# A change to a kernel

A Trainium2 kernel in Tile. Each change is traced through the code before it is run; then its result is given, and at the end why.

## The inputs

From the reference program:

~~~python
kernel_name = 'mk_seq_postln_d1_jaxref_r8_93a8d7'
~~~

The reference program's inputs, by name, type and shape:

~~~text
L0_attn_hidden_states: float32 [2, 512, 512]
L0_attn_Wq: float32 [512, 4096]
L0_attn_bq: float32 [4096]
L0_attn_Wk: float32 [512, 1024]
L0_attn_bk: float32 [1024]
L0_attn_Wv: float32 [512, 1024]
L0_attn_bv: float32 [1024]
L0_attn_Wo: float32 [4096, 512]
L0_attn_bo: float32 [512]
L0_ffn_W_base: float32 [512, 512]
L0_ffn_b_base: float32 [512]
L0_ffn_lora_A: float32 [16, 8, 512]
L0_ffn_lora_B: float32 [16, 512, 8]
L0_ffn_router_W: float32 [16, 512]
L0_ffn_router_b: float32 [16]
L0_ffn_domain_prior: float32 [16]
L0_ffn_active: int32 [4]
~~~

## The kernel

This version passes the check below.

~~~python
from contextlib import ExitStack
import concourse.bass as bass
import concourse.tile as tile
from concourse import mybir
from concourse.bass import ds, ts
from concourse.masks import make_identity
from concourse._compat import with_exitstack
F32 = mybir.dt.float32
I32 = mybir.dt.int32
AF = mybir.ActivationFunctionType
ALU = mybir.AluOpType
AX = mybir.AxisListType
P = 128
H = 32
G = 8
R = H // G
D = 128
HALF = D // 2
THETA = 10000.0
MASKED = -3.0e38
LN_EPS = 1e-5
PRIOR_EPS = 1e-12
SCALING = 2.0
@with_exitstack
def postln_layer_kernel(
    ctx: ExitStack,
    tc: tile.TileContext,
    x: bass.AP,
    Wq: bass.AP,
    bq: bass.AP,
    Wk: bass.AP,
    bk: bass.AP,
    Wv: bass.AP,
    bv: bass.AP,
    Wo: bass.AP,
    bo: bass.AP,
    W_base: bass.AP,
    b_base: bass.AP,
    lora_A: bass.AP,
    lora_B: bass.AP,
    router_W: bass.AP,
    router_b: bass.AP,
    domain_prior: bass.AP,
    active: bass.AP,
    rope: bass.AP,
    out: bass.AP,
):
    nc = tc.nc
    B, S, HID = x.shape
    NT = B * S // P
    TPB = S // P
    KC = HID // P
    E_TOT, RK, _ = lora_A.shape
    O = W_base.shape[0]
    OC = O // P
    EA = active.shape[0]
    EAR = EA * RK
    NU = G * B
    BJ = O // P
    BLK = 32
    QB = P // BLK
    UNIT = S // BLK
    VG = 2
    VN = VG * D
    SCALE = 1.0 / float(D) ** 0.5
    MIXED = NU - 2 * B
    units = [divmod(u, B) for u in range(MIXED)] + [(g, b) for b in range(B) for g in range(G - 2, G)]
    sets = list(range(G - 2)) + [g for b in range(B) for g in range(G - 2, G)]
    NSETS = len(sets)
    def unit(u):
        return units[u]
    def set_of(u):
        return u // B if u < MIXED else MIXED // B + u - MIXED
    def set_units(n):
        return [u for u in range(NU) if set_of(u) == n]
    xf = x.flatten_outer_dims()
    outf = out.flatten_outer_dims()
    const = ctx.enter_context(tc.tile_pool(name="const", bufs=1))
    wow = ctx.enter_context(tc.tile_pool(name="wow", bufs=2))
    work = ctx.enter_context(tc.tile_pool(name="work", bufs=2))
    small = ctx.enter_context(tc.tile_pool(name="small", bufs=8))
    ps_q = ctx.enter_context(tc.tile_pool(name="ps_q", bufs=1, space=bass.MemoryType.PSUM))
    ps_k = ctx.enter_context(tc.tile_pool(name="ps_k", bufs=1, space=bass.MemoryType.PSUM))
    ps_sc = ctx.enter_context(tc.tile_pool(name="ps_sc", bufs=2, space=bass.MemoryType.PSUM))
    ps_ctx = ctx.enter_context(tc.tile_pool(name="ps_ctx", bufs=1, space=bass.MemoryType.PSUM))
    ps_wo = ctx.enter_context(tc.tile_pool(name="ps_wo", bufs=1, space=bass.MemoryType.PSUM))
    dram = ctx.enter_context(tc.tile_pool(name="dram", bufs=2, space=bass.MemoryType.DRAM))
    x_sb = const.tile([P, NT, HID], F32, name="x_sb")
    rope_sb = const.tile([P, 2, S], F32, name="rope_sb")
    bqkT = const.tile([P, H + G], F32, name="bqkT")
    arT = const.tile([P, KC, EAR + EA], F32, name="arT")
    bmT = const.tile([EAR + 1, O], F32, name="bmT")
    lp_bc = const.tile([P, EA], F32, name="lp_bc")
    ident = const.tile([P, P], F32, name="ident")
    maskw = const.tile([P, S], F32, name="maskw")
    eps_sb = const.tile([P, 1], F32, name="eps_sb")
    zt = [const.tile([P, QB, TPB - 1 + par, QB, BLK], F32, name=f"zt_{par}") for par in range(2)]
    proj_stack = ExitStack()
    proj = proj_stack.enter_context(tc.tile_pool(name="proj", bufs=1))
    wts = proj_stack.enter_context(tc.tile_pool(name="wts", bufs=2))
    xT = proj.tile([P, KC, B * S], F32, name="xT")
    xs = proj.tile([P, B, 4, KC // 2, S // 2], F32, name="xs")
    setup_stack = ExitStack()
    setup = setup_stack.enter_context(tc.tile_pool(name="setup", bufs=1))
    wqk = {}
    wos = {}
    wvs = {}
    def load_k(g):
        wk_g = wts.tile([P, KC, D], F32, tag="wk_g", name=f"wk_{g}")
        nc.sync.dma_start(out=wk_g, in_=Wk[:, ts(g, D)].rearrange("(c p) n -> p c n", p=P))
        wqk["k", g] = wk_g
    def load_q(n, k):
        wq_g = wts.tile([P, KC, 2 * D], F32, tag="wq_g", name=f"wq_{n}_{k}", bufs=3)
        lo = (sets[n] * R + 2 * k) * D
        nc.sync.dma_start(out=wq_g, in_=Wq[:, lo : lo + 2 * D].rearrange("(c p) n -> p c n", p=P))
        wqk["q", n, k] = wq_g
    def load_wo(n):
        wo_g = wow.tile([P, R, HID], F32, tag="wo_g", name=f"wo_{n}")
        nc.sync.dma_start(out=wo_g, in_=Wo[ts(sets[n], R * D), :].rearrange("(r p) n -> p r n", p=P))
        wos[n] = wo_g
    def load_wv(gg):
        wv_g = wts.tile([P, KC, VN], F32, tag="wv_g", name=f"wv_{gg}", bufs=1)
        nc.sync.dma_start(out=wv_g, in_=Wv[:, ts(gg, VN)].rearrange("(c p) n -> p c n", p=P))
        bv_g = wts.tile([P, VN], F32, tag="bv_g", name=f"bv_{gg}")
        nc.sync.dma_start(out=bv_g, in_=bv[ts(gg, VN)].partition_broadcast(P))
        wvs[gg] = wv_g, bv_g
    def load_x(t, n):
        nc.sync.dma_start(
            out=x_sb[:, t : t + n, :], in_=xf[t * P : (t + n) * P, :].rearrange("(t p) n -> p t n", p=P))
    make_identity(nc, ident)
    nc.gpsimd.memset(maskw, 0.0)
    tri = setup.tile([P, QB, BLK], F32, name="tri")
    nc.gpsimd.memset(tri, 0.0)
    nc.gpsimd.affine_select(
        out=tri, in_=tri, pattern=[[-BLK, QB], [-1, BLK]], compare_op=ALU.is_ge,
        fill=MASKED, base=0, channel_multiplier=1,
    )
    for r in range(QB):
        nc.gpsimd.tensor_copy(maskw[ts(r, BLK), S - BLK :], tri[ts(r, BLK), r, :])
    nc.gpsimd.memset(eps_sb, LN_EPS)
    for z in zt:
        nc.gpsimd.memset(z, 0.0)
    bqk = setup.tile([H + G, D], F32, name="bqk")
    nc.scalar.dma_start(out=bqk[:H, :], in_=bq.rearrange("(h d) -> h d", d=D))
    nc.scalar.dma_start(out=bqk[H:, :], in_=bk.rearrange("(h d) -> h d", d=D))
    for t in range(TPB):
        load_x(t, 1)
    load_k(0)
    load_q(0, 0)
    nc.sync.dma_start(out=rope_sb, in_=rope[:, 2:4, :])
    load_q(0, 1)
    load_wv(0)
    load_x(TPB, 2)
    load_x(TPB + 2, 2)
    load_k(1)
    bo_bc = setup.tile([P, HID], F32, name="bo_bc")
    nc.sync.dma_start(out=bo_bc, in_=bo.partition_broadcast(P))
    nc.sync.dma_start(out=bmT[EAR : EAR + 1, :], in_=b_base.rearrange("(a n) -> a n", a=1))
    load_q(1, 0)
    load_wo(0)
    act_e = setup.tile([EA, 1], I32, name="act_e")
    act_er = setup.tile([EAR, 1], I32, name="act_er")
    act_p = setup.tile([P, EA], I32, name="act_p")
    act2 = active.rearrange("(a o) -> a o", o=1)
    nc.gpsimd.dma_start(out=act_e, in_=act2)
    for a in range(EA):
        nc.gpsimd.dma_start(out=act_er[ts(a, RK), :], in_=active[a : a + 1].partition_broadcast(RK))
    nc.gpsimd.dma_start(out=act_p, in_=active.partition_broadcast(P))
    lane = setup.tile([P, 1], I32, name="lane")
    nc.gpsimd.iota(lane, pattern=[[0, 1]], base=0, channel_multiplier=1)
    a_act = setup.tile([EAR, HID], F32, name="a_act")
    r_act = setup.tile([EA, HID], F32, name="r_act")
    rb_act = setup.tile([EA, 1], F32, name="rb_act")
    pr_act = setup.tile([EA, 1], F32, name="pr_act")
    b_act = setup.tile([P, EA, BJ * RK], F32, name="b_act")
    def gather_experts():
        def non_negative(idx, n, m, name):
            lift = setup.tile([n, m], I32, name=f"lift_{name}")
            nc.vector.tensor_scalar(lift, idx, 0.0, float(E_TOT), ALU.is_lt, ALU.mult)
            full = setup.tile([n, m], I32, name=f"full_{name}")
            nc.vector.tensor_tensor(full, idx, lift, ALU.add)
            return full
        full_e = non_negative(act_e, EA, 1, "e")
        full_er = non_negative(act_er, EAR, 1, "er")
        full_p = non_negative(act_p, P, EA, "p")
        rank = setup.tile([EAR, 1], I32, name="rank")
        nc.vector.tensor_single_scalar(rank, lane[:EAR, :], RK - 1, op=ALU.bitwise_and)
        idx_a = setup.tile([EAR, 1], I32, name="idx_a")
        row_a = setup.tile([EAR, 1], I32, name="row_a")
        nc.vector.tensor_scalar(row_a, full_er, float(RK), None, ALU.mult)
        nc.vector.tensor_tensor(idx_a, row_a, rank, ALU.add)
        row_b = setup.tile([P, EA], I32, name="row_b")
        nc.vector.tensor_scalar(row_b, full_p, float(P), None, ALU.mult)
        idx_b = setup.tile([P, EA], I32, name="idx_b")
        nc.vector.tensor_tensor(idx_b, row_b, lane.to_broadcast([P, EA]), ALU.add)
        def gather(dst, src, idx):
            nc.gpsimd.indirect_dma_start(
                out=dst, out_offset=None, in_=src,
                in_offset=bass.IndirectOffsetOnAxis(ap=idx, axis=0),
            )
        gather(a_act, lora_A.rearrange("e r n -> (e r) n"), idx_a)
        gather(r_act, router_W, full_e)
        gather(rb_act, router_b.rearrange("(e o) -> e o", o=1), full_e)
        gather(pr_act, domain_prior.rearrange("(e o) -> e o", o=1), full_e)
        for a in range(EA):
            gather(b_act[:, a, :], lora_B.rearrange("e (p j) r -> (e p) (j r)", j=BJ), idx_b[:, a : a + 1])
    def transpose_token_tile(dst, src, pool, tag, copy):
        tp = pool.tile([P, KC, P], F32, tag=tag, name="tp")
        for c in range(KC):
            nc.tensor.transpose(tp[:, c, :], src[:, ts(c, P)], ident)
        copy(dst, tp)
    b_jar = setup.tile([P, BJ, EA, RK], F32, name="b_jar")
    def lora_weights(step):
        if step == 0:
            ta = ps_wo.tile([P, KC, EAR], F32, tag="wx", name="ta")
            for c in range(KC):
                nc.tensor.transpose(ta[:, c, :], a_act[:, ts(c, P)], ident[:EAR, :EAR])
            nc.vector.tensor_copy(arT[:, :, :EAR], ta)
            nc.vector.tensor_copy(b_jar, b_act.rearrange("p a (j r) -> p j a r", r=RK))
        elif step == 1:
            tr = ps_wo.tile([P, KC, EA], F32, tag="wx", name="tr")
            for c in range(KC):
                nc.tensor.transpose(tr[:, c, :], r_act[:, ts(c, P)], ident[:EA, :EA])
            nc.vector.tensor_copy(arT[:, :, EAR:], tr)
        else:
            tbm = ps_wo.tile([EAR, BJ, P], F32, tag="wx", name="tbm")
            for j in range(BJ):
                nc.tensor.transpose(tbm[:, j, :], b_jar[:, j, :, :].rearrange("p a r -> p (a r)"), ident)
            nc.vector.tensor_copy(bmT[:EAR, :].rearrange("k (p j) -> k j p", j=BJ), tbm)
    pr = {}
    def prior_weights(step):
        if step == 0:
            pr_eps = setup.tile([EA, 1], F32, name="pr_eps")
            nc.vector.tensor_scalar(pr_eps, pr_act, PRIOR_EPS, None, ALU.add)
            pr["lp"] = setup.tile([EA, 1], F32, name="lp")
            nc.scalar.activation(pr["lp"], pr_eps, AF.Ln)
        elif step == 1:
            lpb = setup.tile([EA, 1], F32, name="lpb")
            nc.vector.tensor_tensor(lpb, pr["lp"], rb_act, ALU.add)
            ones = setup.tile([EA, P], F32, name="ones")
            nc.vector.memset(ones, 1.0)
            pr["rep"] = setup.tile([EA, P], F32, name="lp_rep")
            nc.vector.tensor_scalar(pr["rep"], ones, lpb, None, ALU.mult)
        else:
            pl = ps_wo.tile([P, EA], F32, tag="wx", name="pl")
            nc.tensor.matmul(pl, lhsT=pr["rep"], rhs=ident[:EA, :EA], start=True, stop=True)
            nc.vector.tensor_copy(lp_bc, pl)
    kT = {}
    qT = {}
    v_sb = {}
    ropes = {}
    psq = {}
    sc = {}
    nmax = {}
    ptile = {}
    rden = {}
    db = {}
    pT = {}
    psc = {}
    ctxT = {}
    pwo = {}
    parts = [(u, i) for u in range(NU) for i in ((2, 3, 0, 1) if u == NU - 1 else range(TPB))]
    def v_mm(gg, t, c, pool, tag):
        if c == 0:
            psq["v", gg, t] = pool.tile([P, VN], F32, tag=tag, name="pv")
        nc.tensor.matmul(
            psq["v", gg, t], lhsT=xT[:, c, ts(t, P)], rhs=wvs[gg][0][:, c, :], start=(c == 0), stop=(c == KC - 1))
    def v_out(gg, t):
        v_sb[gg, t] = work.tile([P, VN], F32, tag="v", name=f"v_{gg}_{t}", bufs=11)
        nc.vector.tensor_tensor(v_sb[gg, t], psq["v", gg, t], wvs[gg][1], ALU.add)
    in_psum = set()
    def proj_mm(key, pool, tag, wt, cols, b, c):
        if c == 0:
            psq[key] = pool.tile([P, S], F32, tag=tag, name="pp")
            in_psum.add(key)
        nc.tensor.matmul(
            psq[key], lhsT=wt[:, c, cols], rhs=xT[:, c, ts(b, S)], start=(c == 0), stop=(c == KC - 1))
    def rope_step(key, bias_col, part, dst):
        q = psq[key]
        lo, hi = slice(0, HALF), slice(HALF, P)
        b_ap = bqkT[:, bias_col : bias_col + 1]
        if part == 0:
            ropes[key] = proj.tile([P, S], F32, tag="t2", name="t2", bufs=2)
        t2 = ropes[key]
        if part == 0:
            nc.vector.scalar_tensor_tensor(
                t2[lo, :], q[hi, :], b_ap[hi, :], rope_sb[hi, 1, :], ALU.add, ALU.mult)
        elif part == 1:
            nc.vector.scalar_tensor_tensor(
                t2[hi, :], q[lo, :], b_ap[lo, :], rope_sb[lo, 1, :], ALU.add, ALU.mult)
        else:
            t1 = proj.tile([P, S], F32, tag="raw0", name="t1", bufs=2) if key in in_psum else q
            nc.vector.scalar_tensor_tensor(t1, q, b_ap, rope_sb[:, 0, :], ALU.add, ALU.mult)
            nc.gpsimd.tensor_tensor(
                dst, t1[:].rearrange("p (n s) -> p n s", s=BLK), t2[:].rearrange("p (n s) -> p n s", s=BLK), ALU.add)
    def k_mm(u, c):
        g, b = unit(u)
        proj_mm(("k", u), ps_k, "k", wqk["k", g], slice(0, D), b, c)
    def k_rope(u, part):
        if part == 0:
            kT[u] = work.tile([P, UNIT, BLK], F32, tag="kT", name=f"kT_{u}")
        rope_step(("k", u), H + unit(u)[0], part, kT[u])
    def q_mm(u, r, c, pool, tag):
        g, b = unit(u)
        proj_mm(("q", u, r), pool, tag, wqk["q", set_of(u), r // 2], ts(r % 2, D), b, c)
    CH = KC // 2
    TH = S // 2
    ws = {}
    halves = {}
    def x_sums(b, step):
        b11, b12, b21, b22 = (
            xT[:, CH * k : CH * (k + 1), b * S + a * TH : b * S + (a + 1) * TH] for k in range(2) for a in range(2))
        t1, t2, t3, t4 = (xs[:, b, k] for k in range(4))
        nc.vector.tensor_tensor(
            *((t1, b12, b11), (t2, b22, t1), (t3, b22, b12), (t4, b21, t2))[step], ALU.subtract)
    def w_block(n, k, head, c_half):
        return wqk["q", n, k][:, CH * c_half : CH * (c_half + 1), ts(head, D)]
    def strassen_sums(engine, a11, a12, a21, a22, s1, s2, s4):
        engine.tensor_tensor(s1, a21, a22, ALU.add)
        engine.tensor_tensor(s2, s1, a11, ALU.subtract)
        engine.tensor_tensor(s4, a12, s2, ALU.subtract)
        engine.tensor_tensor(a21, a11, a21, ALU.subtract)
    def w_sums(n, k):
        w = ws[n, k] = proj.tile([P, 3, CH, D], F32, tag=f"ws{k}", name=f"ws_{n}_{k}")
        strassen_sums(
            nc.gpsimd, *(w_block(n, k, h, c) for h in range(2) for c in range(2)), *(w[:, m] for m in range(3)))
    def product(ps, wt, xt, start):
        for c in range(CH):
            nc.tensor.matmul(
                ps, lhsT=wt[:, c, :], rhs=xt[:, c, :], start=start and c == 0, stop=c == CH - 1,
                skip_group_check=True)
    def q_products(u, k, step):
        n, b = set_of(u), unit(u)[1]
        key = u, k
        w = ws[n, k]
        x1, x2 = (xT[:, CH * c : CH * (c + 1), ts(b, S)] for c in range(2))
        if step == 1:
            halves[key] = {"qx": ps_q.tile([P, TH], F32, tag="qx", name="qx")}
            product(halves[key]["qx"], w_block(n, k, 0, 0), x1[:, :, :TH], True)
        elif step == 2:
            halves[key]["qy"] = ps_q.tile([P, TH], F32, tag="qy", name="qy")
            product(halves[key]["qy"], w_block(n, k, 0, 1), x2[:, :, :TH], True)
        elif step == 6:
            product(halves[key]["qx"], w[:, 1], xs[:, b, 1], False)
        elif step == 5:
            product(halves[key]["qy"], w[:, 0], xs[:, b, 0], True)
        elif step == 7:
            product(halves[key]["qx"], w_block(n, k, 1, 0), xs[:, b, 2], False)
        elif step == 4:
            product(halves[key]["qx"], w_block(n, k, 1, 1), xs[:, b, 3], False)
        else:
            product(halves[key]["qy"], w[:, 2], x2[:, :, TH:], False)
    def q_copy(u, k, name):
        if name == "c21":
            nc.scalar.copy(psq["q", u, 2 * k + 1][:, :TH], halves[u, k]["qx"])
            return
        part = halves[u, k][name] = proj.tile([P, TH], F32, tag=name, name=name)
        nc.scalar.copy(part, halves[u, k]["qx"])
    def q_sum(u, k, step):
        key = u, k
        z = halves[key]
        if step == 0:
            psq["q", u, 2 * k] = proj.tile([P, S], F32, tag="raw0", name="q0", bufs=2)
            nc.vector.tensor_tensor(psq["q", u, 2 * k][:, :TH], z["qy"], z["p1"], ALU.add)
        elif step == 2:
            psq["q", u, 2 * k + 1] = proj.tile([P, S], F32, tag="raw1", name="q1")
            nc.vector.tensor_tensor(psq["q", u, 2 * k + 1][:, TH:], z["qy"], z["u3"], ALU.add)
        else:
            nc.vector.tensor_tensor(psq["q", u, 2 * k][:, TH:], z["qy"], z["u2"], ALU.add)
    def q_rope(u, r, part):
        if u not in qT:
            qT[u] = work.tile([P, UNIT, R, BLK], F32, tag="qT", name=f"qT_{u}")
        rope_step(("q", u, r), unit(u)[0] * R + r, part, qT[u][:, :, r, :])
    def width(s):
        p, n = divmod(s, QB)
        return p, n, (parts[p][1] * QB + n + 1) * BLK
    def score(s):
        p, n, w = width(s)
        u, i = parts[p]
        sc[s] = ps_sc.tile([P, S], F32, tag="sc", name="sc")
        nc.tensor.matmul(
            sc[s][:, :w], lhsT=qT[u][:, i * QB + n].rearrange("p r s -> p (r s)"),
            rhs=kT[u][:].rearrange("p n s -> p (n s)")[:, :w], start=True, stop=True)
    def masked_max(s):
        w = width(s)[2]
        nmax[s] = small.tile([P, 1], F32, tag="nmax", name="nmax")
        nc.vector.tensor_tensor_reduce(
            sc[s][:, :w], sc[s][:, :w], maskw[:, S - w :], -SCALE, -MASKED, ALU.add, ALU.min, nmax[s])
    def exponentials(s):
        w = width(s)[2]
        ptile[s] = work.tile([P, S], F32, tag="p", name=f"p_{s}", bufs=4)
        rden[s] = small.tile([P, 1], F32, tag="den", name="den")
        nc.scalar.activation(
            ptile[s][:, :w], sc[s][:, :w], AF.Exp, bias=nmax[s], scale=-1.0, accum_out=rden[s])
    def reciprocals(s):
        nc.vector.reciprocal(rden[s], rden[s])
    def normalise(s):
        w = width(s)[2]
        nc.scalar.activation(ptile[s][:, :w], ptile[s][:, :w], AF.Copy, scale=rden[s])
    def blocks_transposed(s):
        p, n, w = width(s)
        i = parts[p][1]
        z, last = zt[i % 2], TPB - 2 + i % 2
        if i:
            nc.vector.transpose(
                z[:, :, last - i : last, n, :].rearrange("p q j s -> p j q s"), ptile[s][:, : i * P])
        nc.vector.transpose(z[:, : n + 1, last, n, :], ptile[s][:, i * P : w])
    def blocks_out(p):
        i = parts[p][1]
        z, last = zt[i % 2], TPB - 2 + i % 2
        db[p] = dram.tile([QB, BLK, R, (i + 1) * P], F32, tag=f"db{i}", name=f"db_{p}")
        for r in range(R):
            nc.sync.dma_start(
                out=db[p][:, :, r, :].rearrange("q t x -> t q x"),
                in_=z[ts(r, BLK), :, last - i : last + 1].rearrange("t q j n s -> t q (j n s)"))
    def blocks_in(p):
        i = parts[p][1]
        pT[p] = work.tile([P, R, (TPB - 1 + i % 2) * P], F32, tag=f"pT{i % 2}", name=f"pT_{p}", bufs=1)
        nc.sync.dma_start(out=pT[p][:, :, : (i + 1) * P], in_=db[p][:].rearrange("q t r x -> (q t) r x"))
    def weigh(p, j):
        u, i = parts[p]
        g, b = unit(u)
        if j == 0:
            psc[p] = ps_ctx.tile([P, R, P], F32, tag="ctx", name="pc")
        nc.tensor.matmul(
            psc[p], lhsT=v_sb[g // VG, b * TPB + j][:, ts(g % VG, D)], rhs=pT[p][:, :, ts(j, P)],
            start=(j == 0), stop=(j == i))
    def context_out(p):
        ctxT[p] = work.tile([P, R, P], F32, tag="ctxT", name=f"ctxT_{p}", bufs=3)
        nc.scalar.copy(ctxT[p], psc[p])
    NHALF = HID // 2
    wt = {}
    cs = {}
    pw = {}
    def wo_block(n, c_half, n_half):
        return wos[n][:, CH * c_half : CH * (c_half + 1), ts(n_half, NHALF)]
    def wo_sums(n, step):
        if step == 0:
            wt[n] = wow.tile([P, 3, CH, NHALF], F32, tag="wt", name=f"wt_{n}", bufs=1)
        t1, t2, t4 = (wt[n][:, m] for m in range(3))
        b11, b12, b21, b22 = (wo_block(n, c_half, n_half) for c_half in range(2) for n_half in range(2))
        nc.vector.tensor_tensor(
            *((t1, b12, b11), (t2, b22, t1), (b12, b22, b12), (t4, b21, t2))[step], ALU.subtract)
    def ctx_block(k, head, c_half):
        return ctxT[2 * k + head][:, CH * c_half : CH * (c_half + 1), :]
    def ctx_sums(k):
        c = cs[k] = work.tile([P, 3, CH, P], F32, tag="cs", name=f"cs_{k}", bufs=1)
        strassen_sums(
            nc.gpsimd, *(ctx_block(k, h, c_half) for h in range(2) for c_half in range(2)), *(c[:, n] for n in range(3)))
    def wo_products(k, step):
        n = set_of(parts[2 * k][0])
        if step == 0:
            pw[k, "x"] = ps_wo.tile([P, NHALF], F32, tag="wx", name="wx")
            product(pw[k, "x"], ctx_block(k, 0, 0), wo_block(n, 0, 0), True)
        elif step == 1:
            pw[k, "y"] = ps_wo.tile([P, NHALF], F32, tag="wy", name="wy")
            product(pw[k, "y"], ctx_block(k, 0, 1), wo_block(n, 1, 0), True)
        elif step == 2:
            product(pw[k, "x"], cs[k][:, 1], wt[n][:, 1], False)
        elif step == 3:
            product(pw[k, "y"], cs[k][:, 0], wt[n][:, 0], True)
        elif step == 4:
            product(pw[k, "x"], ctx_block(k, 1, 0), wo_block(n, 0, 1), False)
        elif step == 6:
            product(pw[k, "x"], ctx_block(k, 1, 1), wt[n][:, 2], False)
        elif step == 7:
            product(pw[k, "y"], cs[k][:, 2], wo_block(n, 1, 1), False)
    def wo_add(k, bank, head, n_half):
        u, i = parts[2 * k + head]
        into = x_sb[:, unit(u)[1] * TPB + i, ts(n_half, NHALF)]
        nc.vector.tensor_tensor(into, pw[k, bank], into, ALU.add)
    def wo_adds(k, step):
        for bank, head, n_half in {
            1: (("x", 0, 0),), 2: (("y", 0, 0),), 3: (("x", 0, 1),), 4: (("y", 1, 1),),
            5: (("x", 1, 1),), 7: (("x", 1, 0),), 8: (("y", 0, 1),),
        }.get(step, ()):
            wo_add(k, bank, head, n_half)
    def wo_mm(p, r):
        u, i = parts[p]
        if r == 0:
            pwo[p] = ps_wo.tile([P, HID], F32, tag=("wx", "wy")[p % 2], name="po")
        nc.tensor.matmul(
            pwo[p], lhsT=ctxT[p][:, r, :], rhs=wos[set_of(u)][:, r, :], start=(r == 0), stop=(r == R - 1))
    def wo_out(p):
        u, i = parts[p]
        t = unit(u)[1] * TPB + i
        nc.vector.tensor_tensor(x_sb[:, t, :], pwo[p], x_sb[:, t, :], ALU.add)
    class Norm:
        def __init__(self, pool, n, name):
            self.mv = pool.tile([P, n, 2], F32, name=f"mv_{name}")
            self.rstd = pool.tile([P, n], F32, name=f"rstd_{name}")
            self.pool = pool
        def stats(self, i, src):
            st = self.pool.tile([P, 6], F32, tag="st", name="st", bufs=2)
            nc.vector.bn_stats(st, src)
            nc.vector.bn_aggr(self.mv[:, i, :], st)
        def root(self, lo, hi):
            nc.scalar.activation(self.rstd[:, lo:hi], self.mv[:, lo:hi, 1], AF.Sqrt, bias=eps_sb)
            nc.vector.reciprocal(self.rstd[:, lo:hi], self.rstd[:, lo:hi])
        def apply(self, i, dst, src=None):
            nc.vector.tensor_scalar(
                dst, dst if src is None else src, self.mv[:, i, 0:1], self.rstd[:, i : i + 1], ALU.subtract, ALU.mult)
    class Ffn:
        def __init__(self, name, tiles, pool, small_bank):
            self.name, self.pool, self.n = name, pool, len(tiles)
            self.small_bank = small_bank
            self.where = tiles
            self.tiles = [x_sb[:, t, :] for t in tiles]
            self.norm1 = Norm(pool, self.n, f"a{name}")
            self.norm2 = Norm(pool, self.n, f"f{name}")
            self.xT, self.py, self.y = {}, {}, {}
        def own(self, shape, name):
            return self.pool.tile(shape, F32, name=f"{name}_{self.name}")
        def centre(self, i):
            self.norm1.apply(i, self.tiles[i])
        def transpose(self, i, pool, tag):
            self.xT[i] = self.pool.tile([P, KC, P], F32, tag=f"x1T{self.where[i] % TPB}", name=f"x1T_{self.where[i]}")
            transpose_token_tile(self.xT[i], self.tiles[i], pool, tag, nc.scalar.copy)
        def route(self, i):
            if i == 0:
                self.zl = self.small_bank[0].tile([P, self.n, EAR + EA], F32, tag=self.small_bank[1], name="zl")
            for c in range(KC):
                nc.tensor.matmul(
                    self.zl[:, i, :], lhsT=self.xT[i][:, c, :], rhs=arT[:, c, :],
                    start=(c == 0), stop=(c == KC - 1))
        def logits(self):
            n = self.n
            self.lg = self.own([P, n, EA], "lg")
            lp_all = lp_bc.unsqueeze(1).to_broadcast([P, n, EA])
            nc.vector.tensor_tensor(self.lg, self.zl[:, :, EAR:], lp_all, ALU.add)
            nmx = self.own([P, n], "nmx")
            nc.vector.tensor_reduce(nmx, self.lg, AX.X, ALU.max, negate=True)
            nc.vector.tensor_tensor(
                self.lg, self.lg, nmx.unsqueeze(2).to_broadcast([P, n, EA]), ALU.add)
        def alphas(self):
            n = self.n
            al = self.own([P, n, EA], "al")
            nc.scalar.activation(al, self.lg, AF.Exp)
            sm = self.own([P, n], "sm")
            nc.vector.tensor_reduce(sm, al, AX.X, ALU.add)
            nc.vector.reciprocal(sm, sm)
            nc.vector.tensor_scalar(sm, sm, SCALING, None, ALU.mult)
            nc.vector.tensor_tensor(al, al, sm.unsqueeze(2).to_broadcast([P, n, EA]), ALU.mult)
            self.zs = self.own([P, n, EA, RK], "zs")
            for i in range(n):
                nc.vector.tensor_tensor(
                    self.zs[:, i],
                    self.zl[:, i, :EAR].rearrange("p (a r) -> p a r", r=RK),
                    al[:, i, :].unsqueeze(2).to_broadcast([P, EA, RK]),
                    ALU.mult,
                )
        def ones(self):
            self.zT = self.own([EAR + 1, self.n, P], "zT")
            nc.gpsimd.memset(self.zT[EAR:, :, :], 1.0)
        def low_rank(self):
            tz = self.small_bank[0].tile([EAR, self.n, P], F32, tag=self.small_bank[1], name="tz")
            for i in range(self.n):
                nc.tensor.transpose(tz[:, i, :], self.zs[:, i].rearrange("p a r -> p (a r)"), ident)
            nc.vector.tensor_copy(self.zT[:EAR], tz)
        def base(self, i, c, pool, tag):
            if c == 0:
                self.py[i] = pool.tile([P, O], F32, tag=tag, name="py")
            nc.tensor.matmul(
                self.py[i], lhsT=self.xT[i][:, c, :], rhs=wbT[:, c, :], start=(c == 0), stop=False)
        def finish(self, i):
            nc.tensor.matmul(self.py[i], lhsT=self.zT[:, i, :], rhs=bmT, start=False, stop=True)
            t = self.where[i]
            self.y[i] = self.pool.tile([P, O], F32, tag=f"y{t % TPB}", name=f"y_{t}")
            nc.vector.tensor_tensor(self.y[i], self.py[i], self.tiles[i], ALU.add)
            self.norm2.stats(i, self.y[i])
        def residual(self, i):
            nc.tensor.matmul(self.py[i], lhsT=ident, rhs=self.tiles[i], start=False, stop=False)
        def finish_in_bank(self, i):
            t = self.where[i]
            self.y[i] = self.pool.tile([P, O], F32, tag=f"y{t % TPB}", name=f"y_{t}")
            nc.tensor.matmul(self.py[i], lhsT=self.zT[:, i, :], rhs=bmT, start=False, stop=True)
            self.norm2.stats(i, self.py[i])
        def store(self, i, src=None):
            self.norm2.apply(i, self.y[i], src)
            nc.sync.dma_start(out=outf[ts(self.where[i], P), :], in_=self.y[i])
    NP = len(parts)
    T_END = QB * NP
    T_BEGIN = -8
    LAG_CTX = 12
    LAG_WO = 21
    LAST = QB * TPB * (NU - 2)
    extra = {}
    def put(slot, f):
        extra.setdefault(slot, []).append(f)
    copies = (nc.vector.tensor_copy, nc.scalar.copy)
    def v_tile(gg, t, pool, tag):
        for c in range(KC):
            v_mm(gg, t, c, pool, tag)
    put(T_BEGIN, gather_experts)
    for n, gg, t in [(2 * t - 1, 0, TPB + t) for t in range(TPB)] + [(2 * t + 11, 1, t) for t in range(3)]:
        put(n, lambda gg=gg, t=t: v_tile(gg, t, ps_wo, "wx"))
        put(n + 1, lambda gg=gg, t=t: v_out(gg, t))
    for n in range(TPB):
        put(n, lambda n=n: x_sums(0, n))
        put(n + 12, lambda n=n: x_sums(1, n))
    for k in range(3):
        put(-4 + k, lambda k=k: prior_weights(k))
        put(12 + 2 * k, lambda k=k: lora_weights(k))
    put(1, lambda: load_q(1, 1))
    put(6, lambda: load_wv(1))
    put(9, lambda: load_wo(1))
    for t in range(NT):
        put(2 + t, lambda t=t: nc.gpsimd.tensor_tensor(x_sb[:, t, :], x_sb[:, t, :], bo_bc, ALU.add))
    def q_from(u, k):
        return UNIT * u - 25 + 8 * k
    pairs = [(n, k) for n in range(NSETS) for k in range(R // 2)]
    for m, (n, k) in enumerate(pairs):
        if n:
            put(q_from(set_units(n)[0], k) - 9, lambda n=n, k=k: w_sums(n, k))
        if m > 3:
            before, k_before = pairs[m - 3]
            put(q_from(set_units(before)[-1], k_before) + 8, lambda n=n, k=k: load_q(n, k))
    for g in range(2, G):
        put(2 * UNIT * (g - 1) - 24, lambda g=g: load_k(g))
    for gg in range(2, G // VG):
        put(4 * UNIT * (gg - 1) + 30, lambda gg=gg: load_wv(gg))
    def wo_from(u):
        return UNIT * u + LAG_WO
    for n in range(2, NSETS):
        put(wo_from(set_units(n - 2)[-1] + 1) + 1, lambda n=n: load_wo(n))
    for n in range(NSETS - 2):
        for k in range(4):
            put(wo_from(set_units(n)[0]) - 1 + k, lambda n=n, k=k: wo_sums(n, k))
    plain_at = {}
    free = LAST + LAG_WO + 1
    for p in range(NP - 2 * TPB, NP):
        free = max(free, QB * p + LAG_CTX + parts[p][1] + 2)
        for step in range(2):
            plain_at[free + step] = p, step
        free += 2
    def slot(T):
        uq, step = divmod(T + 24, UNIT)
        kq, step = divmod(step, 8)
        now = B <= uq < NU
        if now and step != 7 and step != 4:
            q_products(uq, kq, {0: 2, 1: 6, 2: 5, 3: 7, 5: 4, 6: 3}[step])
        un, kn = (uq, 1) if kq == 0 else (uq + 1, 0)
        if B <= un < NU and step == 7:
            q_products(un, kn, 1)
        plain_q = T - T_BEGIN < UNIT and divmod(T - T_BEGIN, QB)
        if plain_q:
            r, c = plain_q
            q_mm(1, r, c, *q_banks[r])
        uk, l = divmod(T + UNIT, UNIT)
        if 0 < uk < NU and l < KC:
            k_mm(uk, l)
        gv, tv = divmod(2 * (uk - 3) + (l >= 11), NT)
        gv += 1
        new_v = 0 < gv < G // VG and (gv > 1 or tv >= 3)
        if new_v and l in (7, 8, 11, 12):
            for c in range(2):
                v_mm(gv, tv, 2 * (l in (8, 12)) + c, ps_k, "k")
        kw, sw = divmod(T - LAG_WO, 8)
        products = 0 <= kw < LAST // 8
        if products:
            wo_products(kw, sw)
        plain = plain_at.get(T)
        if plain:
            p, step_o = plain
            wo_mm(p, 2 * step_o)
            wo_mm(p, 2 * step_o + 1)
        if 0 <= T < T_END:
            score(T)
        pc, j = divmod(T - LAG_CTX, QB)
        if 0 <= pc < NP and j <= parts[pc][1]:
            weigh(pc, j)
        if now and step in (0, 2, 4, 6):
            q_copy(uq, kq, ("p1", "u2", "u3", "c21")[step // 2])
        pc, j = divmod(T - 1 - LAG_CTX, QB)
        if 0 <= pc < NP and j == parts[pc][1]:
            context_out(pc)
        if 0 <= T - 3 < T_END:
            normalise(T - 3)
        if 0 <= T - 1 < T_END:
            masked_max(T - 1)
            exponentials(T - 1)
        if products:
            wo_adds(kw, sw)
        if sw == 0 and 0 < kw <= LAST // 8:
            wo_adds(kw - 1, 8)
        if now and step in (1, 5, 7):
            q_sum(uq, kq, {1: 0, 5: 2, 7: 3}[step])
        if 0 <= T - 2 < T_END:
            reciprocals(T - 2)
        if 0 <= T - 4 < T_END:
            blocks_transposed(T - 4)
            if (T - 4) % QB == QB - 1:
                blocks_out((T - 4) // QB)
        if T % QB == 1 and 0 <= T // QB - 2 < NP:
            blocks_in(T // QB - 2)
        if 0 <= (T - LAG_WO + 1) // 8 < LAST // 8 and (T - LAG_WO + 1) % 8 == 0:
            ctx_sums((T - LAG_WO + 1) // 8)
        ur, sr = divmod(T + 24 - 7, UNIT)
        kr, sr = divmod(sr, 8)
        if B <= ur < NU and sr < 6:
            q_rope(ur, 2 * kr + (sr < 3), sr % 3)
        r, part = divmod(T - T_BEGIN - QB, QB)
        if 0 <= r < R and part < 3:
            q_rope(1, r, part)
        if 0 < uk < NU and l in (KC, KC + 1, KC + 2):
            k_rope(uk, l - KC)
        if new_v and l in (10, 14):
            v_out(gv, tv)
        if plain and step_o:
            wo_out(p)
        for f in extra.pop(T, ()):
            f()
    ctx.enter_context(tc.manual_schedule())
    spare = ((ps_wo, "wx"), (ps_wo, "wy"), (ps_ctx, "ctx"), (ps_sc, "sc"))
    q_banks = ((ps_q, "qx"), (ps_q, "qy"), (ps_q, "qx"), (ps_wo, "wy"))
    for t in range(TPB):
        transpose_token_tile(xT[:, :, ts(t, P)], x_sb[:, t, :], *spare[t], copies[t % 2])
    tb = ps_sc.tile([P, H + G], F32, tag="sc", name="tb")
    nc.tensor.transpose(tb, bqk, ident[: H + G, : H + G])
    nc.vector.tensor_copy(bqkT, tb)
    for c in range(KC):
        k_mm(0, c)
    for part in range(3):
        k_rope(0, part)
    for r in range(R):
        for c in range(KC):
            q_mm(0, r, c, *q_banks[r])
        for part in range(3):
            q_rope(0, r, part)
        if r:
            v_tile(0, r - 1, ps_wo, "wx")
            v_out(0, r - 1)
    v_tile(0, R - 1, ps_wo, "wx")
    v_out(0, R - 1)
    for t in range(TPB, NT):
        transpose_token_tile(xT[:, :, ts(t, P)], x_sb[:, t, :], *spare[t % 2 + 2], nc.scalar.copy)
    T_SETUP = 20
    for T in range(T_BEGIN, T_SETUP):
        slot(T)
    setup_stack.close()
    T_PROJ = T_END - 19
    for T in range(T_SETUP, T_PROJ):
        slot(T)
    proj_stack.close()
    ffn_pool = ctx.enter_context(tc.tile_pool(name="ffn", bufs=1))
    wb_sb = ffn_pool.tile([P, OC, HID], F32, name="wb_sb")
    nc.sync.dma_start(out=wb_sb, in_=W_base.rearrange("(c p) n -> p c n", p=P))
    wbT = ffn_pool.tile([P, KC, O], F32, name="wbT")
    order = [i for u, i in parts if u == NU - 1]
    K_BANK, WX, WY = (ps_k, "k"), (ps_wo, "wx"), (ps_wo, "wy")
    QX, QY, SC = (ps_q, "qx"), (ps_q, "qy"), (ps_sc, "sc")
    f0 = [Ffn(f"0{n}", [2 * n, 2 * n + 1], ffn_pool, K_BANK) for n in range(2)]
    fa = Ffn("1a", [TPB + i for i in order[:2]], ffn_pool, K_BANK)
    fb = Ffn("1b", [TPB + order[2]], ffn_pool, WX)
    fc = Ffn("1c", [TPB + order[3]], ffn_pool, WY)
    for f in (*f0, fa, fb, fc):
        f.ones()
    E = T_END
    A = LAST + LAG_WO
    for c in range(OC):
        put(T_PROJ + 5 + c, lambda c=c: transpose_token_tile(wbT[:, :, ts(c, P)], wb_sb[:, c, :], ps_k, "k", nc.scalar.copy))
    put(A + 1, lambda: [f.norm1.root(0, 2) for f in f0])
    for n, f in enumerate(f0):
        for k in range(2):
            put(A + (-7, -6, 0, 0)[2 * n + k], lambda f=f, k=k: f.norm1.stats(k, f.tiles[k]))
            put(A + 1 + n, lambda f=f, k=k: f.centre(k))
            put(A + 3 + n, lambda f=f, k=k: f.transpose(k, *(QX, QY)[k]))
    for n, f in enumerate(f0):
        at = A + 5 + n * 8
        for k in range(2):
            put(at, lambda f=f, k=k: f.route(k))
        put(at, f.logits)
        put(at + 1, f.alphas)
        for k in range(2):
            for c in range(KC):
                put(at + 1 + 2 * k + c // 2, lambda f=f, k=k, c=c: f.base(k, c, *(QX, QY)[k]))
        put(at + 3, f.low_rank)
        for k in range(2):
            put(at + 5, lambda f=f, k=k: f.finish(k))
        put(at + 6, lambda f=f: f.norm2.root(0, 2))
        for k in range(2):
            put(at + 6, lambda f=f, k=k: f.store(k))
    put(E + 8, lambda: fa.norm1.root(0, 2))
    for k in range(2):
        put((E + 2, E + 7)[k], lambda k=k: fa.norm1.stats(k, fa.tiles[k]))
        put(E + 8, lambda k=k: fa.centre(k))
        put(E + 10, lambda k=k: fa.transpose(k, *SC))
        put(E + 11, lambda k=k: fa.route(k))
    put(E + 11, fa.logits)
    put(E + 12, fa.alphas)
    put(E + 9, lambda: (fb.norm1.stats(0, fb.tiles[0]), fb.norm1.root(0, 1), fb.centre(0)))
    put(E + 11, lambda: fb.transpose(0, *QX))
    for T in range(T_PROJ, E + 13):
        slot(T)
    for c in range(KC):
        fa.base(0, c, *SC)
    fc.norm1.stats(0, fc.tiles[0])
    fc.norm1.root(0, 1)
    fc.centre(0)
    fb.route(0)
    fb.logits()
    fb.alphas()
    fa.low_rank()
    for c in range(KC):
        fa.base(1, c, *SC)
    fc.transpose(0, *QY)
    fb.low_rank()
    fa.finish(0)
    fa.finish(1)
    fc.route(0)
    fc.logits()
    fc.alphas()
    fa.norm2.root(0, 2)
    fa.store(0)
    fa.store(1)
    for c in range(KC):
        fb.base(0, c, *QX)
    fb.finish(0)
    fc.low_rank()
    for c in range(KC):
        fc.base(0, c, *QY)
    fc.residual(0)
    fb.norm2.root(0, 1)
    fb.store(0)
    fc.finish_in_bank(0)
    fc.norm2.root(0, 1)
    fc.store(0, fc.py[0])
_INS = [
    'L0_attn_hidden_states', 'L0_attn_Wq', 'L0_attn_bq', 'L0_attn_Wk', 'L0_attn_bk', 'L0_attn_Wv',
    'L0_attn_bv', 'L0_attn_Wo', 'L0_attn_bo', 'L0_ffn_W_base', 'L0_ffn_b_base', 'L0_ffn_lora_A',
    'L0_ffn_lora_B', 'L0_ffn_router_W', 'L0_ffn_router_b', 'L0_ffn_domain_prior', 'L0_ffn_active',
]
_OUTS = [((2, 512, 512), 'float32')]
def _rope_tables(S):
    import numpy as np
    half = np.arange(HALF, dtype=np.float32) / np.float32(HALF)
    inv_freq = np.float32(1.0) / np.float32(THETA) ** half
    ang = (np.arange(S, dtype=np.float32)[None, :] * inv_freq[:, None]).astype(np.float32)
    cos = np.cos(ang.astype(np.float64))
    sin = np.sin(ang.astype(np.float64))
    c = np.concatenate([cos, cos])
    s = np.concatenate([sin, -sin])
    q = 1.0 / np.sqrt(D)
    return np.ascontiguousarray(np.stack([c * q, s * q, c, s], axis=1).astype(np.float32))
def kernel(**inputs):
    import numpy as _np
    import concourse.bacc as _bacc
    import concourse.tile as _tile
    from concourse import mybir as _mybir
    from concourse.bass_utils import run_bass_kernel_spmd as _run
    nc = _bacc.Bacc("TRN2", target_bir_lowering=False, num_devices=1)
    arrays, args = {}, []
    given = [(name, _np.ascontiguousarray(inputs[name])) for name in _INS]
    given.append(("rope_tables", _rope_tables(_OUTS[0][0][1])))
    for name, a in given:
        arrays[f"in_{name}_dram"] = a
        args.append(nc.dram_tensor(f"in_{name}_dram", a.shape, _mybir.dt.from_np(a.dtype), kind="ExternalInput").ap())
    for i, (shape, dtype) in enumerate(_OUTS):
        dt = _mybir.dt.from_np(_np.dtype(dtype))
        args.append(nc.dram_tensor(f"out_{i}_dram", shape, dt, kind="ExternalOutput").ap())
    with _tile.TileContext(nc) as tc:
        postln_layer_kernel(tc, *args)
    r = _run(nc, [arrays], core_ids=[0])
    got = tuple(r.results[0][f"out_{i}_dram"] for i in range(len(_OUTS)))
    return got[0]
~~~

## The check

Each version is built for the chip and then run in the instruction-level simulator with its race detector on. The run must end, and the outputs must be finite and agree with the reference within bounds. A version can fail by a data race, a semaphore race, a deadlock, NaN or inf, wrong values, a read of memory that it has not written, or a refusal by the build. The simulator fills memory that was never written with NaN and refuses most reads of bytes that still belong to an earlier tile. Tile gives a tile its slot at its first write; tiles of one tag take their slots in the order in which the code first writes them, while other ready work may be reordered; a deadlock over slots is found when the kernel is built.

## Change 1, to the kernel above

~~~diff
--- before.py
+++ after.py
@@ -127,8 +127,8 @@
     def load_x(t, n):
         nc.sync.dma_start(
             out=x_sb[:, t : t + n, :], in_=xf[t * P : (t + n) * P, :].rearrange("(t p) n -> p t n", p=P))
+    nc.vector.memset(maskw, 0.0)
     make_identity(nc, ident)
-    nc.gpsimd.memset(maskw, 0.0)
     tri = setup.tile([P, QB, BLK], F32, name="tri")
     nc.gpsimd.memset(tri, 0.0)
     nc.gpsimd.affine_select(
@@ -490,9 +490,10 @@
             self.mv = pool.tile([P, n, 2], F32, name=f"mv_{name}")
             self.rstd = pool.tile([P, n], F32, name=f"rstd_{name}")
             self.pool = pool
-        def stats(self, i, src):
-            st = self.pool.tile([P, 6], F32, tag="st", name="st", bufs=2)
-            nc.vector.bn_stats(st, src)
+        def stats(self, i, *srcs):
+            st = self.pool.tile([P, len(srcs), 6], F32, tag=f"st{len(srcs)}", name="st", bufs=2)
+            for k, src in enumerate(srcs):
+                nc.vector.bn_stats(st[:, k, :], src)
             nc.vector.bn_aggr(self.mv[:, i, :], st)
         def root(self, lo, hi):
             nc.scalar.activation(self.rstd[:, lo:hi], self.mv[:, lo:hi, 1], AF.Sqrt, bias=eps_sb)
@@ -568,16 +569,23 @@
             self.y[i] = self.pool.tile([P, O], F32, tag=f"y{t % TPB}", name=f"y_{t}")
             nc.vector.tensor_tensor(self.y[i], self.py[i], self.tiles[i], ALU.add)
             self.norm2.stats(i, self.y[i])
-        def residual(self, i):
-            nc.tensor.matmul(self.py[i], lhsT=ident, rhs=self.tiles[i], start=False, stop=False)
-        def finish_in_bank(self, i):
+        def half(self, i, n, pool, tag):
+            cols = ts(n, O // 2)
+            py = self.py[i, n] = pool.tile([P, O // 2], F32, tag=tag, name="ph")
+            for c in range(KC):
+                nc.tensor.matmul(py, lhsT=self.xT[i][:, c, :], rhs=wbT[:, c, cols], start=(c == 0), stop=False)
+            nc.tensor.matmul(py, lhsT=ident, rhs=self.tiles[i][:, cols], start=False, stop=False)
+            nc.tensor.matmul(py, lhsT=self.zT[:, i, :], rhs=bmT[:, cols], start=False, stop=True)
+        def store(self, i):
+            self.norm2.apply(i, self.y[i])
+            nc.sync.dma_start(out=outf[ts(self.where[i], P), :], in_=self.y[i])
+        def store_halves(self, i):
             t = self.where[i]
-            self.y[i] = self.pool.tile([P, O], F32, tag=f"y{t % TPB}", name=f"y_{t}")
-            nc.tensor.matmul(self.py[i], lhsT=self.zT[:, i, :], rhs=bmT, start=False, stop=True)
-            self.norm2.stats(i, self.py[i])
-        def store(self, i, src=None):
-            self.norm2.apply(i, self.y[i], src)
-            nc.sync.dma_start(out=outf[ts(self.where[i], P), :], in_=self.y[i])
+            y = self.pool.tile([P, O], F32, tag=f"y{t % TPB}", name=f"y_{t}")
+            for n, queue in enumerate((nc.sync, nc.scalar)):
+                cols = ts(n, O // 2)
+                self.norm2.apply(i, y[:, cols], self.py[i, n])
+                queue.dma_start(out=outf[ts(t, P), cols], in_=y[:, cols])
     NP = len(parts)
     T_END = QB * NP
     T_BEGIN = -8
@@ -713,6 +721,9 @@
     ctx.enter_context(tc.manual_schedule())
     spare = ((ps_wo, "wx"), (ps_wo, "wy"), (ps_ctx, "ctx"), (ps_sc, "sc"))
     q_banks = ((ps_q, "qx"), (ps_q, "qy"), (ps_q, "qx"), (ps_wo, "wy"))
+    idle = ps_sc.tile([P, 2 * P], F32, tag="sc", name="idle")
+    for _ in range(3):
+        nc.tensor.matmul(idle, lhsT=maskw[:, :P], rhs=maskw[:, : 2 * P], start=True, stop=True)
     for t in range(TPB):
         transpose_token_tile(xT[:, :, ts(t, P)], x_sb[:, t, :], *spare[t], copies[t % 2])
     tb = ps_sc.tile([P, H + G], F32, tag="sc", name="tb")
@@ -727,13 +738,15 @@
             q_mm(0, r, c, *q_banks[r])
         for part in range(3):
             q_rope(0, r, part)
-        if r:
-            v_tile(0, r - 1, ps_wo, "wx")
-            v_out(0, r - 1)
-    v_tile(0, R - 1, ps_wo, "wx")
-    v_out(0, R - 1)
-    for t in range(TPB, NT):
-        transpose_token_tile(xT[:, :, ts(t, P)], x_sb[:, t, :], *spare[t % 2 + 2], nc.scalar.copy)
+        if r == 2:
+            for t in range(TPB, NT):
+                transpose_token_tile(xT[:, :, ts(t, P)], x_sb[:, t, :], *spare[t % 2 + 2], nc.scalar.copy)
+        elif r:
+            v_tile(0, r // 2, *spare[r // 2])
+            v_out(0, r // 2)
+    for t in range(2, TPB):
+        v_tile(0, t, *spare[t])
+        v_out(0, t)
     T_SETUP = 20
     for T in range(T_BEGIN, T_SETUP):
         slot(T)
@@ -744,7 +757,6 @@
     proj_stack.close()
     ffn_pool = ctx.enter_context(tc.tile_pool(name="ffn", bufs=1))
     wb_sb = ffn_pool.tile([P, OC, HID], F32, name="wb_sb")
-    nc.sync.dma_start(out=wb_sb, in_=W_base.rearrange("(c p) n -> p c n", p=P))
     wbT = ffn_pool.tile([P, KC, O], F32, name="wbT")
     order = [i for u, i in parts if u == NU - 1]
     K_BANK, WX, WY = (ps_k, "k"), (ps_wo, "wx"), (ps_wo, "wy")
@@ -758,7 +770,8 @@
     E = T_END
     A = LAST + LAG_WO
     for c in range(OC):
-        put(T_PROJ + 5 + c, lambda c=c: transpose_token_tile(wbT[:, :, ts(c, P)], wb_sb[:, c, :], ps_k, "k", nc.scalar.copy))
+        put(T_PROJ + (0, 1, 4, 5)[c], lambda c=c: nc.sync.dma_start(out=wb_sb[:, c, :], in_=W_base[ts(c, P), :]))
+        put(T_PROJ + (4, 5, 8, 9)[c], lambda c=c: transpose_token_tile(wbT[:, :, ts(c, P)], wb_sb[:, c, :], ps_k, "k", nc.scalar.copy))
     put(A + 1, lambda: [f.norm1.root(0, 2) for f in f0])
     for n, f in enumerate(f0):
         for k in range(2):
@@ -771,60 +784,80 @@
             put(at, lambda f=f, k=k: f.route(k))
         put(at, f.logits)
         put(at + 1, f.alphas)
-        for k in range(2):
+        for k in range(2 - n):
             for c in range(KC):
                 put(at + 1 + 2 * k + c // 2, lambda f=f, k=k, c=c: f.base(k, c, *(QX, QY)[k]))
         put(at + 3, f.low_rank)
-        for k in range(2):
-            put(at + 5, lambda f=f, k=k: f.finish(k))
-        put(at + 6, lambda f=f: f.norm2.root(0, 2))
-        for k in range(2):
-            put(at + 6, lambda f=f, k=k: f.store(k))
-    put(E + 8, lambda: fa.norm1.root(0, 2))
     for k in range(2):
-        put((E + 2, E + 7)[k], lambda k=k: fa.norm1.stats(k, fa.tiles[k]))
-        put(E + 8, lambda k=k: fa.centre(k))
-        put(E + 10, lambda k=k: fa.transpose(k, *SC))
-        put(E + 11, lambda k=k: fa.route(k))
-    put(E + 11, fa.logits)
-    put(E + 12, fa.alphas)
-    put(E + 9, lambda: (fb.norm1.stats(0, fb.tiles[0]), fb.norm1.root(0, 1), fb.centre(0)))
-    put(E + 11, lambda: fb.transpose(0, *QX))
-    for T in range(T_PROJ, E + 13):
+        put(A + 10, lambda k=k: f0[0].finish(k))
+        put(A + 11, lambda k=k: (k or f0[0].norm2.root(0, 2), f0[0].store(k)))
+    put(E + 2, lambda: fa.norm1.stats(0, fa.tiles[0]))
+    for T in range(T_PROJ, E + 7):
         slot(T)
+    fz = f0[1]
+    CTX = (ps_ctx, "ctx")
+    fa.norm1.stats(1, fa.tiles[1])
+    fa.norm1.root(0, 2)
+    for k in range(2):
+        fa.centre(k)
+    for r in range(R):
+        wo_mm(NP - 2, r)
+    wo_out(NP - 2)
+    for j in range(2):
+        weigh(NP - 1, j)
+    context_out(NP - 1)
     for c in range(KC):
-        fa.base(0, c, *SC)
+        fz.base(1, c, *QY)
+    fb.norm1.stats(0, fb.tiles[0])
+    fb.norm1.root(0, 1)
+    fb.centre(0)
+    for k in range(2):
+        fa.transpose(k, *SC)
+    for r in range(R):
+        wo_mm(NP - 1, r)
+    wo_out(NP - 1)
+    for k in range(2):
+        fa.route(k)
+    fb.transpose(0, *CTX)
     fc.norm1.stats(0, fc.tiles[0])
     fc.norm1.root(0, 1)
     fc.centre(0)
+    fa.logits()
+    fa.alphas()
+    for k in range(2):
+        fz.finish(k)
+    for c in range(KC):
+        fa.base(0, c, *SC)
     fb.route(0)
     fb.logits()
     fb.alphas()
+    fc.transpose(0, *CTX)
     fa.low_rank()
     for c in range(KC):
         fa.base(1, c, *SC)
-    fc.transpose(0, *QY)
     fb.low_rank()
-    fa.finish(0)
-    fa.finish(1)
     fc.route(0)
     fc.logits()
     fc.alphas()
-    fa.norm2.root(0, 2)
-    fa.store(0)
-    fa.store(1)
+    for k in range(2):
+        fa.finish(k)
+    fz.norm2.root(0, 2)
+    for k in range(2):
+        fz.store(k)
     for c in range(KC):
         fb.base(0, c, *QX)
+    fc.low_rank()
+    fa.norm2.root(0, 2)
+    for k in range(2):
+        fa.store(k)
     fb.finish(0)
-    fc.low_rank()
-    for c in range(KC):
-        fc.base(0, c, *QY)
-    fc.residual(0)
+    fc.half(0, 0, *QY)
     fb.norm2.root(0, 1)
     fb.store(0)
-    fc.finish_in_bank(0)
+    fc.half(0, 1, *CTX)
+    fc.norm2.stats(0, fc.py[0, 0], fc.py[0, 1])
     fc.norm2.root(0, 1)
-    fc.store(0, fc.py[0])
+    fc.store_halves(0)
 _INS = [
     'L0_attn_hidden_states', 'L0_attn_Wq', 'L0_attn_bq', 'L0_attn_Wk', 'L0_attn_bk', 'L0_attn_Wv',
     'L0_attn_bv', 'L0_attn_Wo', 'L0_attn_bo', 'L0_ffn_W_base', 'L0_ffn_b_base', 'L0_ffn_lora_A',
~~~

### Trace

**Step 1. The hunks.**
1. `maskw` is zeroed by VectorE instead of GpSimd.
2. `Norm.stats` takes several sources; `st` becomes [P, len, 6] under tag `st1` or `st2`.
3. `residual` and `finish_in_bank` go. `half`, the plain `store` and `store_halves` come; the `y{t % TPB}` tags stay.
4. Three idle matmuls write a `sc` tile from `maskw`.
5. The prologue reorders `v_tile` and the transposes of tokens 4..7 over `spare`.
6. `wb_sb` is loaded in four DMAs, and its transposes move.
7. The tail is rewritten: the loop stops at E+7, then come `fz`, `fa`, `fb`, `fc`, with banks QX, QY, CTX, SC, WX, WY, K.

**Step 2. The mask and the idle matmuls.** The VectorE memset covers [128, 512] fp32. The GpSimd copies of `tri` write columns 480..511 afterwards, a cross-engine overlap on one tile that Tile tracks. The idle matmuls read columns 0..255, all zero and written. Their output is 256 fp32, 1 KiB, inside one bank. Each has `start=True`, and nobody reads the tile. `sc` has two slots, and later `sc` tiles do not depend on any reader of `idle`. Operands are SBUF and output is PSUM, which TensorE allows.

**Step 3. The prologue.** r=1: `v_tile(0, 0)` goes to `wx`. r=2: tokens 4..7 alternate between `ctx` and `sc`, each copied out at once. r=3: `q_mm(0, 3)` takes `wy`, `q_rope` reads it through part 2, and only then does `v_tile(0, 1)` take `wy`. Then t=2 uses `ctx` and t=3 uses `sc`, each followed by `v_out`. Every earlier tile's last reader is issued before the next first write. `xT` for tokens 4..7 is written before slot T=-8 begins `q_mm(1, ...)`. The load of those tokens was issued beforehand by `load_x(TPB, 2)` and its partner.

**Step 4. Statistics.** For one source `st` is [P, 1, 6]; for `fc` it is [P, 2, 6], filled from two equal halves of 256 columns. Equal counts make the aggregate the full-row mean and variance. Each `bn_stats` over one of `fc`'s two halves has a single PSUM input, legal for VectorE.

**Step 5. Does the shorter loop drop work?** NU=16, NP=64, T_END=256, LAST=224, A=245, T_PROJ=237. The final T is 262. The last unit's parts are 60..63 with i = 2, 3, 0, 1.
- `blocks_transposed` ends at T=259; `blocks_in(63)` is at T=261.
- `weigh(62, 0)` is at T=260 and `context_out(62)` at 261. `weigh(63, j)` would begin at 264; the tail issues j=0, 1 and `context_out(63)`.
- `plain_at`: p=60 at 256, 257; p=61 at 261, 262; p=62 at 263, 264; p=63 at 267, 268. The tail issues all four r of 62 and 63 with `wo_out`.
- Extras: `f0[1]`'s `route` is at 258, and its `low_rank` is at 261. The E+2 statistic is at 258. Nothing remains beyond 262.

So no computation is lost. `fa` takes tokens 6, 7, `fb` token 4, `fc` token 5. Each statistic follows its `wo_out` (p=61 at T=262, p=62 and p=63 in the tail).

**Step 6. `W_base`.** Chunks load at 237, 238, 241, 242 and are transposed at 241, 242, 245, 246 through `k`. The four chunks cover all 512 rows, and `wbT` is complete before the first `base` at 251. `f0[0].route` takes `k` at 250, afterwards.

**Step 7. PSUM tags in the tail.** QX: `fz.base(0)` at 259 and 260, read by `fz.finish(0)`, then `fb.base`. QY: `fz.base(1)`, read by `fz.finish(1)`, then `fc.half(0, 0)`. CTX: context 63 copied, then `fb.transpose`, `fc.transpose`, `fc.half(0, 1)`. WX: `po` 62 added, then `fb`'s `zl`, then `tz`. WY: `po` 63 added, then `fc`'s pair. K: `fa`'s `zl`, read through `alphas`, then `tz`. SC: two transposes, then two bases. In each chain the last reader is issued before the next first write.

**Step 8. SBUF tags of `ffn_pool`, bufs=1.** `x1T2`, `x1T3`: `fz.base(0)` and all of `fz.base(1, c)` come before `fa.transpose`, closed by that placement. `x1T0` and `x1T1` from `f0[0]` were last read by T=254.

Now the `y` tags. `fz` is `f0[1]`, with `where` = [2, 3], so `fz.finish(k)` creates `y_2` under `y2` and `y_3` under `y3`. `fa` has `where` = [6, 7], and 6 % 4 = 2, 7 % 4 = 3. Its `finish` creates `y_6` under `y2` and `y_7` under `y3`, the same single slots. Is `fz`'s y finished with by then? The printed order is `fz.finish(0..1)`, later `fa.finish(0..1)`, and only after that `fz.norm2.root(0, 2)` and `fz.store(0..1)`. `store` runs `norm2.apply(i, self.y[i])` on VectorE, in place over `y_2`, then the DMA of it.

So the first write of `y_6`, VectorE's `tensor_tensor(self.y[i], self.py[i], ...)`, needs the release of `y_2`. That release needs `apply` and its DMA, and `apply` is issued later on the same VectorE queue. The Trainium skill's PSUM page states that the VectorE queue is strict FIFO. The `apply` cannot overtake the add, and the add cannot start before the `apply`.

**Step 9. Can reordering save it?** `ctx.enter_context(tc.manual_schedule())` is active for all of this, and by its name keeps the written order. Its body is not printed. If other ready work could still be moved, `fz.norm2.root` and `apply` need only `mv` and `y_2`, not `fa`'s result, so a free scheduler could escape. In the passing version `f0[1].store` was due at T=264, ahead of `fa.finish`, so that code never posed this question.

**Step 10. The rest.** `y0` and `y1` were stored at T=256, before `fb.finish` and `store_halves`. `half` accumulates base, identity residual and low rank in one 1 KiB group, all groups in separate banks. The two output DMAs write disjoint columns from written halves of y.

**Step 11. Weighing.** Prologue, banks, extras and values close. One cycle stands: `y_6` waits for `y_2`'s release, which sits behind it on VectorE. With the written order kept, it exists on every run and should surface as a slot deadlock when the kernel is built. The remaining doubt is how strictly `manual_schedule` holds that order. Forecast: deadlock.

Verdict before the run: it deadlocks (chance of passing: 6 in 100).

### Result

The version deadlocked.

~~~text
DeadlockException: Deadlock detected!
Tile y_6_6844 (needed by I-6845, InstTensorTensor from kernel.py::570) is waiting for a slot of tag 'y2' of pool 'ffn' (bufs=1); all of that tag's slots are held by y_2_6770.
If the tiles on a line above must be live at the same time, raise bufs= for their tag or give some of them another tag.
  line 894, in kernel: with _tile.TileContext(nc) as tc:
~~~

## Trying a fix

Step 8 found this: `y_6` waits for tag `y2` (bufs=1), held by `y_2`, whose release follows `fa.finish`. Storing `fz` before `fa.finish` supplies the release without more SBUF. `y3` has the same slip and is mended together; `y0` and `y1` are stored earlier.

~~~diff
--- before.py
+++ after.py
@@ -840,9 +840,9 @@
     fc.logits()
     fc.alphas()
-    for k in range(2):
-        fa.finish(k)
     fz.norm2.root(0, 2)
     for k in range(2):
         fz.store(k)
+    for k in range(2):
+        fa.finish(k)
     for c in range(KC):
         fb.base(0, c, *QX)
~~~

Both `fz.finish` calls already precede the moved lines, so `root`, `apply` and the two output DMAs depend on nothing after them. `y2` and `y3` are then released without `fa.finish`, and the add may wait for the DMA but not in a circle. No tile is added and no PSUM order changes. The remaining risk is a fault in the simulated run that the build's deadlock hid, such as the two-part `bn_aggr`; the traced values make that unlikely. Chance of passing: 90 in 100.

The patched version passed the check.

The run confirms that storing `fz` first removes the build's deadlock and that the values hold; the patched version was not run on a chip. The patch cures the fault. Each `fa` add waits until the earlier y of its tag has been stored, as one slot requires; in the patched order that store no longer stands behind the add. A second slot for the tags `y2` and `y3` would be another place to mend, if space allows.

## Why change 1 failed

A tile's first write waits until a slot of its tag is free, so nothing that must run before the slot is freed may itself wait for that write. Here the last use is the output DMA; it waits for `apply`, which the kept written order places behind the write on VectorE. The cycle follows from the tag, `bufs=1` and the order in the code, and the message bears it out. Before the change the order protected these lines: `f0[1].store` sat in a slot of the loop, ahead of `fa.finish`.

On a chip. The build stops while the instructions are being ordered, so no program exists and nothing reaches a chip.

The trace in hindsight. Step 8 decided the case and holds: it worked out 6 % 4 = 2 and saw `fa.finish` issued before `fz.store`.

Step 9 leaned on an unprinted body, `manual_schedule()`, read "by its name"; the result settles that no reordering rescued the build. The message names one pair of tiles; the like pair under `y3` follows from the code. The trace named no second fault, and the patched version passed without showing one.

To carry over. When a change moves a tile's last use (here a store) past the first write of another tile, evaluate both tag strings with real indices and compare bufs with the number of tiles then live, above all where the written order is kept.
